# A change to a kernel

A Trainium2 kernel in raw Bass. Each change is traced through the code before it is run; then its result is given, and at the end why.

## The inputs

The reference program's inputs, by name, type and shape:

~~~text
x: float32 [64, 128, 128]
ctx_1024: float32 [64, 77, 128]
fside_BxSxS2_0: float32 [64, 128, 77]
mask_BxSxS2_ff0: float32 [64, 128, 77]
L0_attn_w_qkv: float32 [384, 128]
L0_attn_w_swiglu: float32 [256, 128]
L0_attn_w_out: float32 [128, 128]
L0_xattn_Wq: float32 [128, 128]
L0_xattn_bq: float32 [128]
L0_xattn_Wk: float32 [128, 128]
L0_xattn_bk: float32 [128]
L0_xattn_Wv: float32 [128, 128]
L0_xattn_bv: float32 [128]
L0_xattn_Wo: float32 [128, 128]
L0_xattn_bo: float32 [128]
L0_ffn_router_w: float32 [8, 128]
L0_ffn_expert_bias: float32 [8]
L0_ffn_w1: float32 [8, 256, 128]
L0_ffn_w3: float32 [8, 256, 128]
L0_ffn_w2: float32 [8, 128, 256]
L0_ffn_sw1: float32 [2, 256, 128]
L0_ffn_sw3: float32 [2, 256, 128]
L0_ffn_sw2: float32 [2, 128, 256]
L1_attn_W_in: float32 [128, 512]
L1_attn_b_in: float32 [512]
L1_attn_conv_w: float32 [256, 1, 4]
L1_attn_conv_b: float32 [256]
L1_attn_x_proj_w: float32 [256, 48]
L1_attn_dt_proj_w: float32 [16, 256]
L1_attn_dt_bias: float32 [256]
L1_attn_A_log: float32 [256, 16]
L1_attn_D_param: float32 [256]
L1_attn_W_out: float32 [256, 128]
L1_attn_b_out: float32 [128]
L1_xattn_Wq: float32 [128, 1024]
L1_xattn_bq: float32 [1024]
L1_xattn_Wk: float32 [128, 1024]
L1_xattn_bk: float32 [1024]
L1_xattn_Wv: float32 [128, 1024]
L1_xattn_bv: float32 [1024]
L1_xattn_Wo: float32 [1024, 128]
L1_xattn_bo: float32 [128]
L1_xattn_ln_gamma: float32 [128]
L1_xattn_ln_beta: float32 [128]
L1_ffn_w_gate: float32 [512, 128]
L1_ffn_w_up: float32 [512, 128]
L1_ffn_w_down: float32 [128, 512]
~~~

## The kernel

This version passes the check below. Parts that the changes do not touch are left out, as marked.

~~~python
from contextlib import ExitStack
import numpy as np
import concourse.bass as bass
from concourse import mybir
F32 = mybir.dt.float32
BF16 = mybir.dt.bfloat16
ALU = mybir.AluOpType
ACT = mybir.ActivationFunctionType
AX = mybir.AxisListType
ds = bass.ds
B, T, D = 64, 128, 128
S2 = 77
GB = 4
NG = B // GB
# ... lines 15 to 18 left out
    def __init__(self, sem, per_pass=1):
        self.sem = sem
        self.per_pass = per_pass
    def at(self, done, k):
        return done * self.per_pass + k + 1
def behind(i, n):
    return not isinstance(i, int) or i >= n
def open_signals(nc, signals, landed):
    with nc.Block() as block:
        @block.sync
        def _(sp):
            for weights in landed:
                sp.wait_ge(weights.sem, weights.value)
            for signal in signals:
                sp.sem_inc(signal.sem, 1)
# ... lines 34 to 42 left out
    def sb(self, name, shape, dt=F32):
        return self.ctx.enter_context(self.nc.sbuf_tensor(name, shape, dt))
# ... lines 45 to 64 left out
def finish_statistics(core, name):
    nc = core.nc
    half_n = D // 2
    with nc.sbuf_tensor(f"{name}_gap", [128, B], F32) as gap, nc.Block() as block:
# ... lines 69 to 73 left out
        def _(dve):
            nc.vector.tensor_tensor(gap[:, :], mean_even, mean_odd, ALU.subtract)
            nc.vector.tensor_tensor(core.mean[:, :], mean_even, mean_odd, ALU.add)
            nc.vector.tensor_tensor(core.rstd[:, :], spread_even, spread_odd, ALU.add).then_inc(folded, 1)
# ... lines 78 to 82 left out
            nc.vector.tensor_tensor(core.rstd[:, :], core.rstd[:, :], gap[:, :], ALU.add).then_inc(folded, 1)
# ... lines 84 to 92 left out
def leave(dve, nc, core, g, steps, total, stats):
    dve.wait_ge(steps.sem, steps.at(g, 1))
    for j in range(GB):
        last = nc.vector.bn_stats(stats[:, j, :], total[:, j, :])
# ... lines 97 to 99 left out
    nc.vector.tensor_copy(core.stats[:, ds(g * GB, GB), :], stats[:, :, :]).then_inc(steps.sem, 1)
# ... lines 101 to 115 left out
def phase_aft(core):
    nc = core.nc
    x = core.x
    with ExitStack() as ctx:
        def sb(name, shape, dt=F32):
            return ctx.enter_context(nc.sbuf_tensor(name, shape, dt))
# ... lines 122 to 124 left out
        def sig(name, per_pass=1):
            signals.append(Signal(ctx.enter_context(nc.semaphore(name)), per_pass))
            return signals[-1]
# ... lines 128 to 155 left out
        x_normed = sig("a_x_normed")
# ... lines 157 to 171 left out
        h_steps = sig("a_h_steps", 2)
# ... lines 173 to 209 left out
        def _(act):
            def square_x(g):
                act.wait_ge(x_in.sem, x_in.at(g, 16))
                act.wait_ge(x_normed.sem, x_normed.at(g, 0))
                for j in range(GB):
                    last = nc.scalar.activation(square[:, 0, j, :], x[:, g * GB + j, :], ACT.Square,
                                                scale=D ** -0.5, accum_out=x_ms[:, j:j + 1])
# ... lines 217 to 221 left out
            def square_qk(g):
                act.wait_ge(qkv_ready.sem, qkv_ready.at(g, 1))
                for j in range(GB):
                    nc.scalar.activation(square[:, 1, j, :], q_ps[:, j, :], ACT.Square,
                                         scale=2 * D ** -0.5, accum_out=qk_ms[:, 0, j:j + 1])
                for j in range(GB):
                    last = nc.scalar.activation(square[:, 2, j, :], k_ps[:, j, :], ACT.Square,
                                                scale=D ** -0.5, accum_out=qk_ms[:, 1, j:j + 1])
                last.then_inc(qk_squared.sem, 1)
            def exp_tanh(g):
                act.wait_ge(qk_rms.sem, qk_rms.at(g, 1))
                act.wait_ge(sums_ready.sem, sums_ready.at(g, 0))
                for j in range(GB):
                    last = nc.scalar.activation(w_kv[:, 0, j, :], k_ps[:, j, :], ACT.Exp,
                                                scale=qk_ms[:, 1, j:j + 1])
                last.then_inc(w_ready.sem, 1)
                act.wait_ge(y_steps.sem, y_steps.at(g, 0))
                for j in range(GB):
                    last = nc.scalar.activation(th_q[:, j, :], q_ps[:, j, :], ACT.Tanh,
                                                scale=qk_ms[:, 0, j:j + 1])
# ... lines 242 to 246 left out
            def tanh_g(g):
                act.wait_ge(ug_ready.sem, ug_ready.at(g, 1))
                act.wait_ge(h_steps.sem, h_steps.at(g, 0))
                nc.scalar.activation(th_g[:, :], g_ps[:, :], ACT.Tanh, scale=0.5).then_inc(th_g_ready.sem, 1)
# ... lines 251 to 265 left out
        def _(dve):
            def normalise(g):
                dve.wait_ge(x_rms.sem, x_rms.at(g, 1))
                dve.wait_ge(x_turned.sem, x_turned.at(g, 0))
                for j in range(GB):
                    last = nc.vector.tensor_scalar(xn[:, j, :], x[:, g * GB + j, :], x_ms[:, j:j + 1],
                                                   None, ALU.mult)
                last.then_inc(x_normed.sem, 1)
# ... lines 274 to 291 left out
            def hidden(g):
                dve.wait_ge(th_g_ready.sem, th_g_ready.at(g, 1))
                dve.wait_ge(o_ready.sem, o_ready.at(g, 0))
                nc.vector.scalar_tensor_tensor(th_g[:, :], th_g[:, :], 1.0, g_ps[:, :],
                                               ALU.add, ALU.mult).then_inc(h_steps.sem, 1)
                dve.wait_ge(h_steps.sem, h_steps.at(g, 1))
                nc.vector.scalar_tensor_tensor(h[:, :], th_g[:, :], 0.5, u_ps[:, :],
                                               ALU.mult, ALU.mult).then_inc(h_steps.sem, 1)
# ... lines 300 to 317 left out
        def _(pe):
            def turn_x(g):
                pe.wait_ge(x_normed.sem, x_normed.at(g, 1))
# ... lines 321 to 350 left out
            def up(g):
                pe.wait_ge(yT_ready.sem, yT_ready.at(g, 1))
                pe.wait_ge(h_steps.sem, h_steps.at(g, 0))
# ... lines 354 to 358 left out
            def down(g):
                pe.wait_ge(h_steps.sem, h_steps.at(g, 2))
# ... lines 361 to 389 left out
def phase_cross0(core):
# ... lines 391 to 395 left out
    with ExitStack() as ctx:
        def sb(name, shape, dt=F32):
            return ctx.enter_context(nc.sbuf_tensor(name, shape, dt))
# ... lines 399 to 401 left out
        def sig(name, per_pass=1):
            signals.append(Signal(ctx.enter_context(nc.semaphore(name)), per_pass))
            return signals[-1]
        shift = sb("b_shift", [128, B])
# ... lines 406 to 408 left out
        xs = sb("b_xs", [128, slots, 128])
# ... lines 410 to 429 left out
        x_normed = sig("b_x_normed")
# ... lines 431 to 450 left out
        def on(i, k):
            return not isinstance(i, int) or 0 <= i + k < B
# ... lines 453 to 478 left out
        def _(pool):
            def lower(i, s):
                pool.wait_ge(top_ready.sem, top_ready.at(i, 1))
                nc.gpsimd.tensor_tensor(p[:, s, :, :], p[:, s, :, :],
                                        top[:, s, :].unsqueeze(2).broadcast_to([128, heads, S2]),
                                        ALU.subtract).then_inc(lowered.sem, 1)
# ... lines 485 to 495 left out
            def add_bo(i, s):
                pool.wait_ge(x_normed.sem, x_normed.at(i, 1))
# ... lines 498 to 509 left out
        def _(act):
            def normalise(i, s):
                if isinstance(i, int) and i == 0:
                    act.wait_ge(prepared.sem, prepared.at(0, 1))
                if behind(i, slots):
                    act.wait_ge(x_turned.sem, x_turned.at(i - slots, 1))
                    act.wait_ge(bo_added.sem, bo_added.at(i - slots, 1))
                nc.scalar.activation(xs[:, s, :], x[:, ds(i, 1), :].rearrange("p a d -> p (a d)"), ACT.Identity,
                                     bias=shift[:, ds(i, 1)],
                                     scale=core.rstd[:, ds(i, 1)]).then_inc(x_normed.sem, 1)
# ... lines 520 to 524 left out
            def copy_q(i, s):
# ... lines 526 to 528 left out
                nc.scalar.activation(qT[:, s, :], q_ps, ACT.Identity,
                                     bias=core.w["b_bq"][:, 0:1]).then_inc(q_ready.sem, 1)
# ... lines 531 to 539 left out
            def copy_c(i, s):
# ... lines 541 to 543 left out
                nc.scalar.activation(cT[:, s, :], c_ps, ACT.Identity,
                                     bias=core.w["b_bv"][:, 0:1]).then_inc(cT_ready.sem, 1)
# ... lines 546 to 613 left out
        def _(pe):
            def turn_x(i, s):
                pe.wait_ge(x_normed.sem, x_normed.at(i, 1))
                if behind(i, 1):
                    pe.wait_ge(v_ready.sem, v_ready.at(i - 1, 1))
                nc.tensor.transpose(xT_ps, xs[:, s, :], core.ident[:, :]).then_inc(x_turned.sem, 1)
# ... lines 620 to 690 left out
def phase_moe(core):
# ... lines 692 to 696 left out
    with ExitStack() as ctx:
        def sb(name, shape, dt=F32):
            return ctx.enter_context(nc.sbuf_tensor(name, shape, dt))
# ... lines 700 to 702 left out
        def sig(name, per_pass=1):
            signals.append(Signal(ctx.enter_context(nc.semaphore(name)), per_pass))
            return signals[-1]
        xs = sb("m_xs", [128, GB, 128])
# ... lines 707 to 724 left out
        x_normed = sig("m_x_normed")
# ... lines 726 to 771 left out
        def _(dve):
            def normalise(g):
                if behind(g, 1):
                    dve.wait_ge(acc_steps.sem, acc_steps.at(g - 1, 1))
                for j in range(GB):
                    last = nc.vector.tensor_scalar(xs[:, j, :], x[:, g * GB + j, :],
                                                   core.mean[:, ds(g * GB + j, 1)],
                                                   core.rstd[:, ds(g * GB + j, 1)], ALU.subtract, ALU.mult)
                last.then_inc(x_normed.sem, 1)
            def compare(g):
# ... lines 782 to 792 left out
                nc.vector.tensor_tensor(share[:, :, :], logits[:, :, :],
                                        top[:, :].unsqueeze(2).broadcast_to([128, GB, routed]),
                                        ALU.subtract).then_inc(route_steps.sem, 1)
# ... lines 796 to 807 left out
            def weigh(g):
# ... lines 809 to 817 left out
                nc.vector.tensor_tensor(weight[:, :, :], weight[:, :, :],
                                        share_sum[:, :].unsqueeze(2).broadcast_to([128, GB, routed]),
# ... lines 820 to 829 left out
            def gather(g, d):
                dve.wait_ge(down_ready.sem, down_ready.at(g, d + 1))
                if d == 0:
                    dve.wait_ge(left_steps.sem, left_steps.at(g, 0))
                    nc.vector.tensor_tensor(acc[:, :, :].rearrange("p b d -> p (b d)"),
                                            xs[:, :, :].rearrange("p b d -> p (b d)"), o_ps[:, 0, :],
# ... lines 836 to 843 left out
            def body(g, more):
# ... lines 845 to 848 left out
                for d in range(1 + routed):
# ... lines 850 to 855 left out
                    if d == 4 and more:
                        normalise(g + 1)
# ... lines 858 to 864 left out
                nc.vector.tensor_copy(core.x[:, ds(g * GB, GB), :], acc[:, :, :]).then_inc(left_steps.sem, 1)
                dve.wait_ge(left_steps.sem, left_steps.at(g, 2))
                nc.vector.tensor_copy(core.stats[:, ds(g * GB, GB), :], stats[:, :, :]).then_inc(left_steps.sem, 1)
            normalise(0)
# ... lines 869 to 872 left out
        def _(pe):
            def turn(g):
                pe.wait_ge(x_normed.sem, x_normed.at(g, 1))
                if behind(g, 1):
                    pe.wait_ge(xT_ready.sem, xT_ready.at(g - 1, 1))
                for j in range(GB):
                    last = nc.tensor.transpose(turn_ps[:, j * 128:(j + 1) * 128], xs[:, j, :], core.ident[:, :])
# ... lines 880 to 918 left out
def phase_scan(core):
# ... lines 920 to 927 left out
    with ExitStack() as ctx:
        def sb(name, shape, dt=F32):
            return ctx.enter_context(nc.sbuf_tensor(name, shape, dt))
# ... lines 931 to 933 left out
        def sig(name, per_pass=1):
            signals.append(Signal(ctx.enter_context(nc.semaphore(name)), per_pass))
            return signals[-1]
# ... lines 937 to 942 left out
        shift = sb("s_shift", [128, B])
        xs = sb("s_xs", [128, GB, 128])
# ... lines 945 to 961 left out
        bc_dram = nc.dram_tensor("s_bc_scratch", [NG, 2 * states, GT], F32, kind="Internal").ap()
# ... lines 963 to 970 left out
        x_normed = sig("s_x_normed")
# ... lines 972 to 1002 left out
        def ahead(g, n):
            return not isinstance(g, int) or g + n < NG
        def around(eng, body):
            body(0, 0)
            with eng.Fori(1, NG - 4, 2) as g:
                body(g, 1)
                body(g + 1, 0)
            for g in range(NG - 3, NG):
# ... lines 1011 to 1014 left out
        def _(sp):
            def store_rows(g):
                sp.wait_ge(proj_copied.sem, proj_copied.at(g, 1))
                sp.dma_start(bc_dram[ds(g, 1), :, :].rearrange("a n t -> (a n) t"), bc_rows[:, :]
                             ).then_inc(bc_stored.sem, 16)
                sp.wait_ge(bc_stored.sem, bc_stored.at(g, 16))
            def load_b(g, c):
# ... lines 1022 to 1025 left out
                sp.dma_start(b_sb[:, own, :].rearrange("p n t -> p (n t)"),
                             bc_dram[ds(g, 1), own, :].rearrange("a n t -> a (n t)").broadcast_to(
                                 [128, per_chunk * GT])).then_inc(b_in[c].sem, 16)
            def load_c(g, c):
# ... lines 1030 to 1036 left out
                sp.dma_start(c_sb[:, c % 2, :, :].rearrange("p n t -> p (n t)"),
                             bc_dram[ds(g, 1), own, :].rearrange("a n t -> a (n t)").broadcast_to(
# ... lines 1039 to 1046 left out
            for g in range(NG):
                load_c(g, 2)
                if g + 1 < NG:
# ... lines 1050 to 1053 left out
                if g + 1 < NG:
# ... lines 1055 to 1059 left out
        def _(pool):
            nc.gpsimd.memset(xT[:, :, 0:taps - 1], 0.0).then_inc(cleared.sem, 1)
            nc.gpsimd.memset(dtT[:, :], 1.0).then_inc(cleared.sem, 1)
            def add_bo(g, s):
                pool.wait_ge(x_normed.sem, x_normed.at(g, 1))
                nc.gpsimd.tensor_tensor(x[:, ds(g * GB, GB), :], xs[:, :, :],
                                        core.w["s_bo"][:, :].unsqueeze(1).broadcast_to([128, GB, 128]),
                                        ALU.add).then_inc(bo_added.sem, 1)
            def fix_conv(g, s):
                pool.wait_ge(z_copied.sem, z_copied.at(g, halves))
                if isinstance(g, int) and g == 0:
                    pool.wait_ge(prepared.sem, prepared.at(0, 5))
                first = conv[:, :, :, 0:taps - 1]
                nc.gpsimd.tensor_tensor(first, first,
                                        early[:, :, :].unsqueeze(2).broadcast_to([128, halves, GB, taps - 1]),
                                        ALU.subtract).then_inc(conv_fixed.sem, 1)
# ... lines 1076 to 1100 left out
            def drive_state(g, s, n):
# ... lines 1102 to 1110 left out
                nc.gpsimd.tensor_tensor(drive[:, n % 2, :, :], du[:, s, :, :],
                                        b_sb[:, n, :].unsqueeze(1).broadcast_to([128, halves, GT]),
# ... lines 1113 to 1138 left out
        def _(act):
            nc.scalar.activation(decay_rate[:, :, :], core.w["s_A_log"][:, :, :], ACT.Exp).then_inc(rates.sem, 1)
            def normalise(g, s):
                if isinstance(g, int) and g == 0:
                    act.wait_ge(prepared.sem, prepared.at(0, 1))
                if behind(g, 1):
                    act.wait_ge(bo_added.sem, bo_added.at(g - 1, 1))
                    act.wait_ge(x_turned.sem, x_turned.at(g - 1, 1))
                for j in range(GB):
                    last = nc.scalar.activation(xs[:, j, :], x[:, g * GB + j, :], ACT.Identity,
                                                bias=shift[:, ds(g * GB + j, 1)],
                                                scale=core.rstd[:, ds(g * GB + j, 1)])
                last.then_inc(x_normed.sem, 1)
            def copy_xT(g, s):
                act.wait_ge(x_turned.sem, x_turned.at(g, 1))
                if isinstance(g, int) and g == 0:
# ... lines 1155 to 1159 left out
            def copy_conv(g, s, m):
                act.wait_ge(z_ready.sem, z_ready.at(g, m + 1))
                if isinstance(g, int) and g == 0 and m == 0:
# ... lines 1163 to 1165 left out
                nc.scalar.activation(conv[:, m, :, :].rearrange("p b t -> p (b t)"), f_ps[:, m, :], ACT.Identity,
                                     bias=conv_bias[:, m:m + 1]).then_inc(z_copied.sem, 1)
            def copy_res(g, s, m):
# ... lines 1169 to 1171 left out
                nc.scalar.activation(res[:, m, :], f_ps[:, m, :], ACT.Identity,
                                     bias=core.w["s_b_in"][:, 2 + m:3 + m]).then_inc(z_copied.sem, 1)
            def tanh_conv(g, s):
# ... lines 1175 to 1178 left out
                nc.scalar.activation(conv_sig[:, :, :], conv[:, :, :, :].rearrange("p h b t -> p h (b t)"),
                                     ACT.Tanh, scale=0.5).then_inc(conv_th.sem, 1)
            def open_conv(g, s):
                act.wait_ge(conv_th.sem, conv_th.at(g, 1))
                nc.scalar.activation(conv_sig[:, :, :], conv_sig[:, :, :], ACT.Copy, scale=0.5,
                                     bias=0.5).then_inc(conv_gate.sem, 1)
            def tanh_res(g, s):
# ... lines 1186 to 1188 left out
                nc.scalar.activation(res_sig[:, :, :], res[:, :, :], ACT.Tanh, scale=0.5).then_inc(res_th.sem, 1)
            def open_res(g, s):
                act.wait_ge(res_th.sem, res_th.at(g, 1))
                nc.scalar.activation(res_sig[:, :, :], res_sig[:, :, :], ACT.Copy, scale=0.5,
                                     bias=0.5).then_inc(res_open.sem, 1)
# ... lines 1194 to 1210 left out
            def soft_exp(g, s):
                act.wait_ge(raw_taken.sem, raw_taken.at(g, 1))
                nc.scalar.activation(soft[:, :, :], soft[:, :, :], ACT.Exp, scale=-1.0).then_inc(soft_steps.sem, 1)
            def soft_ln(g, s):
                act.wait_ge(soft_steps.sem, soft_steps.at(g, 1))
                nc.scalar.activation(soft[:, :, :], soft[:, :, :], ACT.Ln, bias=1.0).then_inc(soft_steps.sem, 1)
            def decay_state(g, s, n):
                if n == 0:
                    act.wait_ge(delta_ready.sem, delta_ready.at(g, 1))
                    if isinstance(g, int) and g == 0:
                        act.wait_ge(prepared.sem, prepared.at(0, 7))
                for m in range(halves):
# ... lines 1223 to 1226 left out
                    nc.scalar.activation(
                        decay[:, m, :, 1:], delta[:, s, m, :].rearrange("p (b t) -> p b t", t=T)[:, :, 1:],
                        ACT.Exp, scale=core.neg_rate[:, m, n:n + 1]).then_inc(decay_ready.sem, 1)
            def body(g, s):
                for n in range(states):
# ... lines 1232 to 1249 left out
                    if n == 13 and ahead(g, 3):
                        normalise(g + 3, 1 - s)
# ... lines 1252 to 1257 left out
            normalise(0, 0)
            copy_xT(0, 0)
            normalise(1, 1)
# ... lines 1261 to 1273 left out
            normalise(2, 0)
# ... lines 1275 to 1282 left out
        def _(dve):
            nc.vector.scalar_tensor_tensor(shift[:, :], core.mean[:, :], -1.0, core.rstd[:, :],
                                           ALU.mult, ALU.mult).then_inc(prepared.sem, 1)
            nc.vector.tensor_tensor(
                tap_w[:, :, :], core.w["s_w_in"][:, 0:256].unsqueeze(1).broadcast_to([128, taps, 256]),
# ... lines 1288 to 1295 left out
            nc.vector.tensor_tensor(early[:, :, :], early[:, :, :],
                                    core.w["s_b_in"][:, 0:halves].unsqueeze(2).broadcast_to(
# ... lines 1298 to 1301 left out
            nc.vector.tensor_tensor(skip_w[:, :, :], core.ident[:, :].unsqueeze(1).broadcast_to([128, halves, 128]),
                                    core.w["s_D"][:, :].unsqueeze(2).broadcast_to([128, halves, 128]),
# ... lines 1304 to 1317 left out
            def read_state(g, s, n):
# ... lines 1319 to 1327 left out
                nc.vector.tensor_tensor(read[:, n % deep, :, :], state[:, :, :],
                                        c_sb[:, n // per_chunk % 2, n % per_chunk, :].unsqueeze(1).broadcast_to(
# ... lines 1330 to 1338 left out
            def leave_group(g, s):
                dve.wait_ge(o_ready.sem, o_ready.at(g, 1))
                dve.wait_ge(bo_added.sem, bo_added.at(g, 1))
                here = x[:, ds(g * GB, GB), :].rearrange("p b d -> p (b d)")
                nc.vector.tensor_tensor(here, f1_ps, here, ALU.add).then_inc(x_steps.sem, 1)
                dve.wait_ge(x_steps.sem, x_steps.at(g, 1))
                for j in range(GB):
                    last = nc.vector.bn_stats(core.stats[:, ds(g * GB + j, 1), :].rearrange("p a s -> p (a s)"),
                                              x[:, ds(g * GB + j, 1), :].rearrange("p a d -> p (a d)"))
# ... lines 1348 to 1357 left out
            gate_y(NG - 1, 1)
            leave_group(NG - 1, 1)
        @block.tensor
        def _(pe):
            def turn(g, s):
                pe.wait_ge(x_normed.sem, x_normed.at(g, 1))
                if behind(g, 1):
                    pe.wait_ge(z_copied.sem, z_copied.at(g - 1, 3))
                for j in range(GB):
                    last = nc.tensor.transpose(f0_ps[:, j * 128:(j + 1) * 128], xs[:, j, :], core.ident[:, :])
                last.then_inc(x_turned.sem, 1)
            def project_conv(g, s, m):
                if m == 0:
                    pe.wait_ge(xT_ready.sem, xT_ready.at(g, 1))
                    if isinstance(g, int) and g == 0:
# ... lines 1373 to 1403 left out
            def skip(g, s):
                if isinstance(g, int) and g == 0:
# ... lines 1406 to 1463 left out
            project_out(NG - 1, 1)
def phase_cross1(core):
# ... lines 1466 to 1471 left out
    with ExitStack() as ctx:
        def sb(name, shape, dt=F32):
            return ctx.enter_context(nc.sbuf_tensor(name, shape, dt))
# ... lines 1475 to 1477 left out
        def sig(name, per_pass=1):
            signals.append(Signal(ctx.enter_context(nc.semaphore(name)), per_pass))
            return signals[-1]
        ctxT = sb("c_ctxT", [128, 2, S2])
        xs = sb("c_xs", [128, 2, 128])
# ... lines 1483 to 1506 left out
        x_normed = sig("c_x_normed")
# ... lines 1508 to 1528 left out
        scaled = sig("c_scaled")
# ... lines 1530 to 1536 left out
        def _(sp):
            def load(i, s):
# ... lines 1539 to 1541 left out
                sp.dma_start(ctxT[:, s, :], core.ins["ctxT"][:, ds(i, 1), :].rearrange("p a s -> p (a s)")
                             ).then_inc(loaded.sem, 16)
            load(0, 0)
            with sp.Fori(1, B - 2, 2) as i:
                load(i, 1)
                load(i + 1, 0)
            load(B - 1, 1)
        @block.gpsimd
        def _(pool):
# ... lines 1551 to 1557 left out
            def gamma_beta(i, s):
# ... lines 1559 to 1561 left out
                nc.gpsimd.tensor_tensor(total[:, :], inner[:, :], core.w["c_gamma"][:, :],
                                        ALU.mult).then_inc(scaled.sem, 1)
                pool.wait_ge(scaled.sem, scaled.at(i, 1))
                nc.gpsimd.tensor_tensor(total[:, :], total[:, :], xs_beta[:, s, :],
                                        ALU.add).then_inc(summed.sem, 1)
            def add_biases(i, s):
                pool.wait_ge(x_normed.sem, x_normed.at(i, 1))
# ... lines 1569 to 1572 left out
                nc.gpsimd.tensor_tensor(xs_bo[:, s, :], xs[:, s, :], core.w["c_bo"][:, :], ALU.add)
                nc.gpsimd.tensor_tensor(xs_beta[:, s, :], xs[:, s, :], core.w["c_beta"][:, :],
                                        ALU.add).then_inc(bo_added.sem, 1)
            def divide(i, s):
                pool.wait_ge(norm_steps.sem, norm_steps.at(i, 2))
                nc.gpsimd.tensor_tensor(p[:, s, :, :], p[:, s, :, :],
                                        norm[:, s, :].unsqueeze(2).broadcast_to([128, heads, S2]),
# ... lines 1580 to 1589 left out
        def _(act):
# ... lines 1591 to 1595 left out
            def exp(i, s):
                act.wait_ge(lowered.sem, lowered.at(i, 1))
                nc.scalar.activation(p[:, s, :, :], p[:, s, :, :], ACT.Exp, scale=dk ** -0.5).then_inc(exped.sem, 1)
# ... lines 1599 to 1630 left out
        def _(dve):
            def normalise(i, s):
                if behind(i, 2):
                    dve.wait_ge(bo_added.sem, bo_added.at(i - 1, 0))
                if behind(i, 2):
                    dve.wait_ge(x_turned.sem, x_turned.at(i - 1, 0))
                nc.vector.tensor_scalar(xs[:, s, :], x[:, i, :], core.mean[:, ds(i, 1)],
                                        core.rstd[:, ds(i, 1)], ALU.subtract,
                                        ALU.mult).then_inc(x_normed.sem, 1)
            def add_qk(i, s, n):
                if n == 0 and behind(i, 2):
                    dve.wait_ge(scored.sem, scored.at(i - 1, 0))
                dst, bias, width = ((q, "c_bq", 128), (k, "c_bk", S2))[n // 2]
                rows = slice(half * (n % 2), half * (n % 2 + 1))
                dve.wait_ge(qk_ps_ready.sem, qk_ps_ready.at(i, n + 1))
                nc.vector.tensor_tensor(
                    dst[:, s, rows, :],
                    (f1_ps, f0_ps)[n % 2][:, 0:half * width].rearrange("p (b t) -> p b t", t=width),
                    core.w[bias][:, rows].unsqueeze(2).broadcast_to([128, half, width]),
# ... lines 1650 to 1663 left out
            def lower(i, s):
# ... lines 1665 to 1667 left out
                nc.vector.tensor_tensor(
                    p[:, s, :, :].rearrange("p (r j) s -> p r j s", r=banks), scores,
                    top[:, s, :].rearrange("p (r j) -> p r j", r=banks).unsqueeze(3).broadcast_to(
                        [128, banks, per, S2]), ALU.subtract).then_inc(lowered.sem, 1)
# ... lines 1672 to 1688 left out
            def inner_norm(i, s):
                dve.wait_ge(inner_rstd.sem, inner_rstd.at(i, 1))
                nc.vector.tensor_scalar(inner[:, :], inner[:, :], inner_mv[:, 0:1], inner_mv[:, 1:2],
                                        ALU.subtract, ALU.mult).then_inc(inner_steps.sem, 1)
# ... lines 1693 to 1698 left out
            def step(i, s, stages):
                if "d" in stages:
                    inner_sum(i - 1, 1 - s)
                if "a" in stages:
                    normalise(i + 2, s)
# ... lines 1704 to 1723 left out
        def _(pe):
            def turn_x(i, s):
                pe.wait_ge(x_normed.sem, x_normed.at(i, 1))
                if behind(i, 1):
                    pe.wait_ge(v_ready.sem, v_ready.at(i - 1, 2))
                nc.tensor.transpose(f0_ps[:, 0:128], xs[:, s, :], core.ident[:, :]).then_inc(x_turned.sem, 1)
# ... lines 1730 to 1824 left out
def phase_quantised(core):
# ... lines 1826 to 1831 left out
    pairs = B // 2
    half_n = D // 2
    with ExitStack() as ctx:
        def sb(name, shape, dt=F32):
            return ctx.enter_context(nc.sbuf_tensor(name, shape, dt))
# ... lines 1837 to 1839 left out
        def sig(name, per_pass=1):
            signals.append(Signal(ctx.enter_context(nc.semaphore(name)), per_pass))
            return signals[-1]
        ones = sb("q_ones", [128, 128])
        ident16 = sb("q_ident16", [128, 128], BF16)
        w_sum = sb("q_w_sum", [128, 3])
        w_mean = sb("q_w_mean", [128, 3])
# ... lines 1847 to 1853 stand in the diff
        x_scale = sb("q_x_scale", [128, GB])
        x_back = sb("q_x_back", [128, GB, 2])
        x_scaled = sb("q_x_scaled", [128, GB, 128])
        xq = sb("q_xq", [128, GB, 128], BF16)
        xqT = sb("q_xqT", [128, GB, 128], BF16)
# ... lines 1859 to 1866 left out
        mean = sb("q_mean", [128, GB])
        gap = sb("q_gap", [128, GB])
        spread = sb("q_spread", [128, GB])
        rstd = sb("q_rstd", [128, GB])
        result = sb("q_result", [128, GB, 128])
        g_ps = ps("q_g_ps", [128, 2, inner])
        u_ps = ps("q_u_ps", [128, 2, inner])
        hT_ps = [ps(f"q_hT_ps{e}", [128, 2 * inner], BF16)[:, 0:inner] for e in range(2)]
        xT_ps = ps("q_xT_ps", [128, 2 * GB * 128], BF16)[:, 0:GB * 128]
# ... lines 1876 to 1882 stand in the diff
        kept = sig("q_kept")
        x_steps = sig("q_x_steps", 3)
        back_ready = sig("q_back_ready")
        scaled = sig("q_scaled")
        xq_ready = sig("q_xq_ready")
# ... lines 1888 to 1892 left out
        h_steps = sig("q_h_steps", 5)
        rescaled = sig("q_rescaled", 2)
        hq_ready = sig("q_hq_ready", 2)
        h_turned = sig("q_h_turned", 2)
        hT_ready = sig("q_hT_ready", 2)
        o_ready = sig("q_o_ready", 2)
# ... lines 1899 to 1905 stand in the diff
        stored = sig("q_stored", 16)
        def on(k, d, count=pairs):
            return not isinstance(k, int) or 0 <= k + d < count
        def around(eng, step):
            for g in range(-2, 2):
                step(g)
            with eng.Fori(2, NG - 2) as g:
                step(g)
            for g in range(NG - 2, NG + 2):
# ... lines 1915 to 1918 left out
        def _(sp):
            for g in range(NG):
                sp.wait_ge(result_ready.sem, result_ready.at(g, 1))
                sp.dma_start(core.out[ds(g * GB, GB), :, :].rearrange("b t d -> t b d"),
                             result[:, :, :]).then_inc(stored.sem, 16)
            sp.wait_ge(stored.sem, stored.at(NG - 1, 16))
        @block.gpsimd
# ... lines 1926 to 1933 stand in the diff
                mean_odd, spread_odd = stats[:, :, 4], stats[:, :, 5]
                pool.wait_ge(stat_ready.sem, stat_ready.at(2 * g + 1, 1))
                if behind(g, 1):
                    pool.wait_ge(centred.sem, centred.at(g - 1, 1))
                    pool.wait_ge(result_ready.sem, result_ready.at(g - 1, 1))
                nc.gpsimd.tensor_tensor(gap[:, :], mean_even, mean_odd, ALU.subtract)
                nc.gpsimd.tensor_tensor(mean[:, :], mean_even, mean_odd, ALU.add)
                nc.gpsimd.tensor_tensor(spread[:, :], spread_even, spread_odd, ALU.add).then_inc(fin_steps.sem, 1)
                pool.wait_ge(fin_steps.sem, fin_steps.at(g, 1))
                pool.sem_inc(scalar_begun.sem, 1)
                nc.gpsimd.tensor_scalar(mean[:, :], mean[:, :], 0.5, None, ALU.mult)
                nc.gpsimd.tensor_tensor(gap[:, :], gap[:, :], gap[:, :], ALU.mult).then_inc(fin_steps.sem, 1)
                pool.wait_ge(fin_steps.sem, fin_steps.at(g, 2))
                pool.sem_inc(scalar_begun.sem, 1)
# ... lines 1948 to 1951 left out
                pool.sem_inc(scalar_begun.sem, 1)
# ... lines 1953 to 1955 left out
                nc.gpsimd.tensor_tensor(rstd[:, :], spread[:, :], core.minus_half[:, 0:GB], ALU.pow)
                if behind(g, 1):
                    pool.wait_ge(stored.sem, stored.at(g - 1, 16))
                nc.gpsimd.tensor_tensor(result[:, :, :], x[:, ds(g * GB, GB), :],
                                        mean[:, :].unsqueeze(2).broadcast_to([128, GB, 128]),
                                        ALU.subtract).then_inc(centred.sem, 1)
                pool.wait_ge(centred.sem, centred.at(g, 1))
                nc.gpsimd.tensor_tensor(result[:, :, :], result[:, :, :],
                                        rstd[:, :].unsqueeze(2).broadcast_to([128, GB, 128]),
                                        ALU.mult).then_inc(result_ready.sem, 1)
# ... lines 1966 to 1988 stand in the diff
                    act.wait_ge(ones_ready.sem, ones_ready.at(0, 1))
                if behind(g, 1):
                    act.wait_ge(xq_ready.sem, xq_ready.at(g - 1, 1))
                for j in range(GB):
                    last = nc.scalar.activation(x_scaled[:, j, :], xs[:, j, :], ACT.Identity, bias=whole[:, 0:1],
                                                scale=x_scale[:, j:j + 1])
                last.then_inc(scaled.sem, 1)
# ... lines 1996 to 2001 left out
            def gate(k, g, s, e):
# ... lines 2003 to 2007 left out
                nc.scalar.activation(silu[:, e, :], g_ps[:, e, :], ACT.Silu,
                                     scale=x_back[:, 2 * s + e, 0:1]).then_inc(silu_ready.sem, 1)
            def rescale_h(k, s, e):
                act.wait_ge(h_steps.sem, h_steps.at(k, 4))
                nc.scalar.activation(h[:, s, e, :], h[:, s, e, :], ACT.Identity, bias=whole[:, 0:1],
                                     scale=h_scale[:, s, e:e + 1]).then_inc(rescaled.sem, 1)
            def copy_h(k, e):
                act.wait_ge(h_turned.sem, h_turned.at(k, e + 1))
                if behind(k, 1):
                    act.wait_ge(o_ready.sem, o_ready.at(k - 1, e + 1))
                nc.scalar.activation(hqT[:, e, :], hT_ps[e], ACT.Copy).then_inc(hT_ready.sem, 1)
# ... lines 2019 to 2044 stand in the diff
            last.then_inc(prep_steps.sem, 1)
            nc.vector.tensor_copy(ident16[:, :], core.ident[:, :])
            dve.wait_ge(sum_ready.sem, sum_ready.at(0, 1))
            nc.vector.tensor_scalar(w_mean[:, :], sum_ps, 1.0 / (D * inner), 1e-5, ALU.mult,
# ... lines 2049 to 2057 left out
            nc.vector.tensor_scalar(w_scaled[:, :, :], w_scaled[:, :, :], to_whole, 1.0, ALU.subtract,
# ... lines 2059 to 2062 left out
            def peak_x(g):
                dve.wait_ge(x_normed.sem, x_normed.at(g, 1))
                if behind(g, 1):
                    dve.wait_ge(back_ready.sem, back_ready.at(g - 1, 1))
                nc.vector.tensor_reduce(x_top[:, :], xs[:, :, :], AX.X, ALU.max,
# ... lines 2068 to 2072 left out
                if behind(g, 1):
                    dve.wait_ge(scaled.sem, scaled.at(g - 1, 1))
                nc.vector.reciprocal(x_scale[:, :], x_top[:, :]).then_inc(x_steps.sem, 1)
            def back_x(g):
# ... lines 2077 to 2080 left out
                nc.vector.tensor_tensor(x_back[:, :, :], x_top[:, :].unsqueeze(2).broadcast_to([128, GB, 2]),
                                        w_mean[:, 0:2].unsqueeze(1).broadcast_to([128, GB, 2]),
                                        ALU.mult).then_inc(back_ready.sem, 1)
            def whole_x(g):
                dve.wait_ge(scaled.sem, scaled.at(g, 1))
                if behind(g, 1):
                    dve.wait_ge(x_turned.sem, x_turned.at(g - 1, 1))
                nc.vector.tensor_scalar(xq[:, :, :], x_scaled[:, :, :], to_whole, 127.0, ALU.subtract,
                                        ALU.min).then_inc(xq_ready.sem, 1)
            def product(k, s, e):
                dve.wait_ge(silu_ready.sem, silu_ready.at(k, e + 1))
                if behind(k, 2):
                    dve.wait_ge(hq_ready.sem, hq_ready.at(k - 2, e + 1))
                nc.vector.scalar_tensor_tensor(h[:, s, e, :], u_ps[:, e, :], x_back[:, 2 * s + e, 1:2], silu[:, e, :],
                                               ALU.mult, ALU.mult).then_inc(produced.sem, 1)
                dve.wait_ge(produced.sem, produced.at(k, e + 1))
                nc.vector.tensor_reduce(h_top[:, s, e:e + 1], h[:, s, e, :], AX.X, ALU.max,
                                        apply_absolute_value=True).then_inc(h_steps.sem, 1)
            def whole_h(k, s, e):
                dve.wait_ge(rescaled.sem, rescaled.at(k, e + 1))
                if behind(k, 1):
                    dve.wait_ge(h_turned.sem, h_turned.at(k - 1, e + 1))
                nc.vector.tensor_scalar(hq[:, e, :], h[:, s, e, :], to_whole, 127.0, ALU.subtract,
                                        ALU.min).then_inc(hq_ready.sem, 1)
            def scales_h(k, s):
                dve.wait_ge(h_steps.sem, h_steps.at(k, 2))
                nc.vector.tensor_scalar(h_top[:, s, :], h_top[:, s, :], 1e-5, 1.0 / 127.0, ALU.max,
# ... lines 2108 to 2113 stand in the diff
                                        ALU.mult).then_inc(h_steps.sem, 1)
            def leave(k, g, s):
                dve.wait_ge(o_ready.sem, o_ready.at(k, 2))
                dve.wait_ge(h_steps.sem, h_steps.at(k, 5))
                dve.wait_ge(kept.sem, kept.at(g, 1))
                for e in range(2):
                    here = x[:, ds(g * GB + 2 * s + e, 1), :].rearrange("p a d -> p (a d)")
# ... lines 2121 to 2124 left out
                for e in range(2):
                    dve.wait_ge(added.sem, added.at(k, e + 1))
                    dve.sem_inc(stat_begun.sem, 1)
                    last = nc.vector.bn_stats(stats[:, 2 * s + e, :],
                                              x[:, ds(g * GB + 2 * s + e, 1), :].rearrange("p a d -> p (a d)"))
                last.then_inc(stat_ready.sem, 1)
# ... lines 2131 to 2150 stand in the diff
                        peak_x(g + 2)
            around(dve, step)
        @block.tensor
        def _(pe):
            pe.wait_ge(ones_ready.sem, ones_ready.at(0, 1))
# ... lines 2156 to 2190 left out
            def step(g):
                for s in range(2):
# ... lines 2193 to 2198 left out
                    if s == 1 and on(g, 2, NG):
# ... lines 2200 to 2204 left out
def build(nc, ins, out):
    with ExitStack() as ctx:
        core = Core(nc, ctx, ins, out)
        core.x = core.sb("x", [128, B, 128])
        core.stats = core.sb("stats", [128, B, 6])
        core.mean = core.sb("mean", [128, B])
        core.rstd = core.sb("rstd", [128, B])
        core.minus_half = core.sb("minus_half", [128, B])
        core.euler = core.sb("euler", [128, 32])
        core.ln_eps = core.sb("ln_eps", [128, 1])
        core.neg_rate = core.sb("neg_rate", [128, 2, 16])
        core.rms_eps = core.sb("rms_eps", [128, 2 * GB])
        core.folded = ctx.enter_context(nc.semaphore("folded"))
        core.rstd_ready = ctx.enter_context(nc.semaphore("rstd_ready"))
        core.w = {}
        core.landed = {phase: Landed(ctx.enter_context(nc.semaphore(f"weights_{phase}")), len(names))
                       for phase, names in WEIGHTS.items()}
# ... lines 2222 to 2241 left out
        self.sem = sem
# ... lines 2243 to 2313 left out
def kernel(**inputs):
# ... lines 2315 to 2320 left out
    out = nc.dram_tensor("out_0_dram", (B, T, D), F32, kind="ExternalOutput").ap()
# ... lines 2322 to 2324 left out
~~~

## The check

Each version is built for the chip and then run in the instruction-level simulator with its race detector on. The run must end, and the outputs must be finite and agree with the reference within bounds. A version can fail by a data race, a semaphore race, a deadlock, NaN or inf, wrong values, a read of memory that it has not written, or a refusal by the build. The simulator fills memory that was never written with NaN and refuses most reads of bytes that still belong to an earlier tile.

## Change 1, to the kernel above

~~~diff
--- before.py
+++ after.py
@@ -1847,7 +1847,6 @@
         w_scale = sb("q_w_scale", [128, 3])
         w_scaled = sb("q_w_scaled", [128, 3, inner])
         ternary = sb("q_ternary", [128, 3, inner], BF16)
-        shift = sb("q_shift", [128, B])
         whole = sb("q_whole", [128, 1])
         xs = sb("q_xs", [128, GB, 128])
         x_top = sb("q_x_top", [128, GB])
@@ -1876,7 +1875,7 @@
         o_ps = ps("q_o_ps", [128, 512])
         sum_ps = o_ps[:, 0:3]
         ones_ready = sig("q_ones_ready")
-        shift_ready = sig("q_shift_ready")
+        x_centred = sig("q_x_centred")
         prep_steps = sig("q_prep_steps", 6)
         sum_ready = sig("q_sum_ready")
         x_normed = sig("q_x_normed")
@@ -1899,7 +1898,7 @@
         added = sig("q_added", 2)
         stat_begun = sig("q_stat_begun", 2)
         stat_ready = sig("q_stat_ready")
-        scalar_begun = sig("q_scalar_begun", 7)
+        scalar_begun = sig("q_scalar_begun", 4)
         fin_steps = sig("q_fin_steps", 5)
         centred = sig("q_centred")
         result_ready = sig("q_result_ready")
@@ -1926,8 +1925,20 @@
         def _(pool):
             nc.gpsimd.memset(whole[:, :], to_whole)
             nc.gpsimd.memset(ones[:, :], 1.0).then_inc(ones_ready.sem, 1)
+            def normalise(g):
+                if behind(g, 1):
+                    pool.wait_ge(scaled.sem, scaled.at(g - 1, 1))
+                    pool.wait_ge(kept.sem, kept.at(g - 1, 1))
+                nc.gpsimd.tensor_tensor(xs[:, :, :], x[:, ds(g * GB, GB), :],
+                                        core.mean[:, ds(g * GB, GB)].unsqueeze(2).broadcast_to([128, GB, 128]),
+                                        ALU.subtract).then_inc(x_centred.sem, 1)
+                pool.wait_ge(x_centred.sem, x_centred.at(g, 1))
+                nc.gpsimd.tensor_tensor(xs[:, :, :], xs[:, :, :],
+                                        core.rstd[:, ds(g * GB, GB)].unsqueeze(2).broadcast_to([128, GB, 128]),
+                                        ALU.mult).then_inc(x_normed.sem, 1)
             def keep(g):
                 pool.wait_ge(x_normed.sem, x_normed.at(g, 1))
+                pool.sem_inc(scalar_begun.sem, 1)
                 nc.gpsimd.tensor_copy(x[:, ds(g * GB, GB), :], xs[:, :, :]).then_inc(kept.sem, 1)
             def finish(g):
                 mean_even, spread_even = stats[:, :, 1], stats[:, :, 2]
@@ -1966,23 +1977,13 @@
             def step(g):
                 for s in range(2):
                     if s == 0 and on(g, 2, NG):
+                        normalise(g + 2)
                         keep(g + 2)
                     if s == 1 and on(g, -1, NG):
                         finish(g - 1)
             around(pool, step)
         @block.scalar
         def _(act):
-            def normalise(g):
-                if isinstance(g, int) and g == 0:
-                    act.wait_ge(shift_ready.sem, shift_ready.at(0, 1))
-                if behind(g, 1):
-                    act.wait_ge(scaled.sem, scaled.at(g - 1, 1))
-                    act.wait_ge(kept.sem, kept.at(g - 1, 1))
-                for j in range(GB):
-                    last = nc.scalar.activation(xs[:, j, :], x[:, ds(g * GB + j, 1), :].rearrange("p a d -> p (a d)"),
-                                                ACT.Identity, bias=shift[:, ds(g * GB + j, 1)],
-                                                scale=core.rstd[:, ds(g * GB + j, 1)])
-                last.then_inc(x_normed.sem, 1)
             def rescale_x(g):
                 act.wait_ge(x_steps.sem, x_steps.at(g, 3))
                 if isinstance(g, int) and g == 0:
@@ -2019,26 +2020,22 @@
             def step(g):
                 for s in range(2):
                     k = 2 * g + s
-                    if on(k, 1):
-                        for e in range(2):
+                    for e in range(2):
+                        if on(k, 1):
                             gate(k + 1, g + s, 1 - s, e)
+                        if on(k, 0):
+                            rescale_h(k, s, e)
                     if on(k, 0):
-                        rescale_h(k, s, 0)
-                        rescale_h(k, s, 1)
-                    if s == 0 and on(g, 2, NG):
-                        normalise(g + 2)
+                        copy_h(k, 0)
                     if s == 1 and on(g, 2, NG):
                         rescale_x(g + 2)
                     if on(k, 0):
-                        copy_h(k, 0)
                         copy_h(k, 1)
                     if s == 1 and on(g, 2, NG):
                         copy_x(g + 2)
             around(act, step)
         @block.vector
         def _(dve):
-            nc.vector.scalar_tensor_tensor(shift[:, :], core.mean[:, :], -1.0, core.rstd[:, :],
-                                           ALU.mult, ALU.mult).then_inc(shift_ready.sem, 1)
             for n, name in enumerate(names):
                 last = nc.vector.tensor_reduce(w_sum[:, n:n + 1], core.w[name][:, :], AX.X, ALU.add,
                                                apply_absolute_value=True)
@@ -2108,6 +2105,8 @@
                                         ALU.mult).then_inc(h_steps.sem, 1)
                 dve.wait_ge(h_steps.sem, h_steps.at(k, 3))
                 nc.vector.reciprocal(h_scale[:, s, :], h_top[:, s, :]).then_inc(h_steps.sem, 1)
+            def back_h(k, s):
+                dve.wait_ge(h_steps.sem, h_steps.at(k, 3))
                 if behind(k, 2):
                     dve.wait_ge(added.sem, added.at(k - 2, 2))
                 nc.vector.tensor_tensor(h_back[:, s, :], h_top[:, s, :], w_mean[:, 2:3].broadcast_to([128, 2]),
@@ -2131,20 +2130,19 @@
             def step(g):
                 for s in range(2):
                     k = 2 * g + s
+                    for e in range(2):
+                        if on(k, 1):
+                            product(k + 1, 1 - s, e)
+                        if on(k, 0):
+                            whole_h(k, s, e)
+                    if on(k, 1):
+                        scales_h(k + 1, 1 - s)
                     if on(k, -1):
                         leave(k - 1, g - 1 + s, 1 - s)
+                    if on(k, 1):
+                        back_h(k + 1, 1 - s)
                     if s == 1 and on(g, 2, NG):
                         whole_x(g + 2)
-                    if on(k, 1):
-                        product(k + 1, 1 - s, 0)
-                    if on(k, 0):
-                        whole_h(k, s, 0)
-                    if on(k, 1):
-                        product(k + 1, 1 - s, 1)
-                    if on(k, 0):
-                        whole_h(k, s, 1)
-                    if on(k, 1):
-                        scales_h(k + 1, 1 - s)
                     if s == 0 and on(g, 1, NG):
                         back_x(g + 1)
                     if s == 0 and on(g, 2, NG):
~~~

### Trace

1. Hunks in order.
 - `q_shift` ([128, 64] F32) goes.
 - `shift_ready` becomes `x_centred`.
 - `scalar_begun` goes from 7 to 4 per pass.
 - Pool gains `normalise(g)`, which writes `xs` in two ops, and `keep` gains a `sem_inc`.
 - Pool's `step` calls `normalise(g + 2)` before `keep(g + 2)`.
 - ACT loses its `normalise`.
 - ACT's step interleaves `gate(k+1, e)` with `rescale_h(k, e)` and puts `copy_h(k, 0)` before `rescale_x`.
 - DVE loses the `shift` op.
 - `scales_h` is split, with its last op in `back_h`.
 - DVE's step runs products, `whole_h`, `scales_h`, `leave`, `back_h`, `whole_x`.

2. Does anything still need `shift` or `shift_ready`? The op that wrote `shift`, its one printed reader (the old ACT `normalise`) and the one wait all go together. `sig` appends `x_centred` to `signals`, so it is opened like the others. `at(done, k)` includes the extra 1 from `open_signals`.

3. Are the new Pool operands legal? All are SBUF F32: `x[:, ds(g*GB, GB), :]` is [128, 4, 128], and the statistics are [128, 4] broadcast to the same shape, a form that `finish` also uses. No PSUM operand appears, so the Trainium skill's GPSIMD rule against PSUM is respected. `core.mean` and `core.rstd` are not the local `mean` and `rstd` that `finish` writes, so later groups still see the original statistics.

4. Are `core.mean` and `core.rstd` ordered before Pool's read? They are written under `finish_statistics`, in its own `nc.Block()`. Weights are waited on only by SP in the block of `open_signals` and are then used by every engine, so the kernel's blocks must order engines at their end. The old ACT code also read `core.rstd` and `x` across that boundary.

5. Pool's in-place chain: the first op increments `x_centred`, and the second waits `x_centred.at(g, 1)`, which is g+2 with the opening increment. At g = 0 the value goes 1 to 2; at g = 15 it reaches 17. `keep` waits `x_normed.at(g, 1)`, so `xs` is complete before the copy, and the first op's read of `x` is complete before `keep` overwrites that slice.

6. Can `normalise(g)` overwrite `xs` too early? Its readers are `peak_x` (DVE), `rescale_x` (ACT) and `keep` (Pool). It waits `scaled.at(g-1, 1)` and `kept.at(g-1, 1)`. `scaled` follows `x_steps.at(g-1, 3)`, which `peak_x` precedes. All three readers are covered.

7. `scalar_begun`: three `pool.sem_inc` lines are printed in `finish`, and `keep` adds one, making 4. The earlier constant of 7 did not match the three printed lines; more could stand in the omitted ones. `per_pass` acts only through `at`, and no printed line waits on this signal, so the constant decides no printed wait.

8. `h_steps` after the split: per k, two reduces give 1 and 2, `scales_h` gives 3 and 4, `back_h` gives 5. `leave(k-1)` now stands between 4 and 5 of k+1, but increments nothing on `h_steps`. With k = 4, `leave(3)` waits 5·3+6 = 21; `back_h(3)` and `back_h(4)` are already issued, so the wait can be met. `rescale_h(k)` waits step 4, which still follows the reciprocal.

9. `h_back` slot: `back_h(k+1, 1-s)` overwrites the slot read by `leave(k-1, ..., 1-s)`. It waits `added.at(k-1, 2)`, and `leave(k-1)` precedes it on DVE. This is why the split is needed: left in `scales_h`, that wait would stand before the `leave` that satisfies it.

10. `h_top`: `product(k+1)` now reduces into slot 1-s before `leave(k-1)` waits for `back_h(k-1)`. Is the older read finished? In the previous step `scales_h(k)` waited `h_steps.at(k, 2)`, a count that includes `back_h(k-1)`'s increment. That orders it. For `h`, `product(k+1)` waits `hq_ready.at(k-1, e+1)`. For `h_scale`, `whole_h(k-1, ...)` already waited `rescaled`.

11. `x_back`: `product(2g+1)` still precedes `back_x(g+1)` at s = 0, and `product(2g+2)` follows at s = 1. The single buffer keeps its order.

12. First trips. Step -2, s = 0: Pool `normalise(0)` and `keep(0)`, DVE `peak_x(0)`. At s = 1: ACT `rescale_x(0)`, DVE `whole_x(0)`. Step -1: Pool `normalise(1)` waits `scaled.at(0, 1)`, already issued by ACT; DVE does `back_x(0)` and `peak_x(1)`. At s = 1, k = -1: `gate(0, e)`, `product(0, e)`, `scales_h(0)`, `back_h(0)`, `whole_x(1)`. `whole` is guarded by `ones_ready` in `rescale_x(0)`, before any `rescale_h`.

13. A cycle between ACT and DVE? Middle k: `gate(k+1, 0)`, `product(k+1, 0)`, `rescale_h(k, 0)`, `whole_h(k, 0)`, then e = 1. `rescale_h(k)` needs `scales_h(k)` from DVE's previous step. The chain moves forward.

14. A cycle through Pool? `finish(g-1)` follows `normalise(g+2)`, which needs `rescale_x(g+1)` from ACT step g-1. That needs `copy_h(2g-1, 0)` and `peak_x(g+1)`, neither of which needs `finish(g-1)` on the printed lines. `peak_x(g+2)` needs `normalise(g+2)`, behind `finish(g-2)`, whose `stat_ready` came from DVE step g-1. No ring.

15. A cycle through PE? `rescale_x(g+2)` now follows `copy_h(k, 0)`, which waits `h_turned.at(k, 1)`. If PE issued its `x` transpose for g+2 before the first `h` transpose of k, it would wait for `xq_ready`, hence `scaled`, hence that later transpose. PE's step body is largely left out. ACT's `copy_x` stands after both `copy_h` calls in both versions, which suits `h` transposes first but does not prove it. For the projection the old order is proof: ACT ran `gate(k+1)` before `rescale_x(g+2)`, so PE must project k+1 before transposing group g+2.

16. Does moving `leave(k-1)` after the products trap PE? In the old ACT queue both `gate(k+1, e)` stood before `rescale_h(k, 0)`, so the projections of k+1 had to precede PE work on k's `hq`. The output matmul for k, the one that needs `o_ps` released, comes after. No ring here.

17. Last trip, g = NG = 16, k = 32: `on(32, -1)` allows `leave(31)`, while products, `whole_h` and `back_h` are off. Pool then runs `finish(15)`, and SP waits for its store.

18. No certain fault stands. The riskiest new access is Pool's rewrite of `xs`, closed by `pool.wait_ge(scaled.sem, scaled.at(g - 1, 1))` with the `kept` wait. The remaining doubt is a deadlock if the unseen PE order is the adverse one in step 15. A pass is forecast.

Verdict before the run: it passes the check (chance of passing: 82 in 100).

### Result

The version passed the check. It also gave the right result on a Trainium2 chip.

## Why change 1 passed

A near version deadlocked:

~~~text
DeadlockException: Deadlock detected!
simulate(): machine quiescent with 9 timeline(s) still parked — deadlock:
  Core 0: DVE waits for an instruction of its own.
  The program has branches, so an instruction said to be still to come may never run.
  Core 0: DVE is stuck at I-10940 (TensorTensor, kernel.py:2110): q_added (Sem254) is 1 and must be >= 3. DVE I-10944 (TensorScalarPtr, kernel.py:2118) would add 1, but comes 2 instructions after this wait, on the same engine; 19 more instructions would add to it.
[cut]
~~~

From that version to this one:

~~~diff
--- before.py
+++ after.py
@@ -2106,4 +2106,6 @@
                 dve.wait_ge(h_steps.sem, h_steps.at(k, 3))
                 nc.vector.reciprocal(h_scale[:, s, :], h_top[:, s, :]).then_inc(h_steps.sem, 1)
+            def back_h(k, s):
+                dve.wait_ge(h_steps.sem, h_steps.at(k, 3))
                 if behind(k, 2):
                     dve.wait_ge(added.sem, added.at(k - 2, 2))
@@ -2138,4 +2140,6 @@
                     if on(k, -1):
                         leave(k - 1, g - 1 + s, 1 - s)
+                    if on(k, 1):
+                        back_h(k + 1, 1 - s)
                     if s == 1 and on(g, 2, NG):
                         whole_x(g + 2)
~~~

The place most likely to break is DVE's new order, which puts `scales_h(k + 1, 1 - s)` before `leave(k - 1, g - 1 + s, 1 - s)`. The write of `h_back` for k+1 reuses the slot that `leave(k - 1)` reads, so it must wait for `added.at(k - 1, 2)`, and `leave(k - 1)` supplies that count on the same queue. The line that keeps it right is `back_h(k + 1, 1 - s)`, placed after `leave`.

The near version kept the wait and the `h_back` write inside `scales_h`. At k = 1 it ran `scales_h(2, 0)` first and waited for `added.at(0, 2)` = 0·2 + 2 + 1 = 3, while only the opening increment had arrived. The message says this: `q_added` "is 1 and must be >= 3", and the instruction that would add 1 comes later "on the same engine". That instruction belongs to `leave(0)`.

The rule comes from the code and the message: an engine's queue cannot pass a wait whose increments stand behind it. Splitting also keeps the `h_steps` order: the reciprocal gives 4, `back_h` gives 5, and `leave(k - 1)` needs only 5(k - 1) + 6, whose last increment was issued earlier.

The trace in hindsight. The forecast was right, and step 9 decided it: it named the wait that would stand before its own `leave`, which is the near version's deadlock. Only the label in step 17 is false: `range(NG - 2, NG + 2)` runs on to g = 17, where no printed guard is met, so g = 16 is the last trip that does work and not the last trip. Recounted: step 8's 5·3 + 6 = 21 and step 5's 17 at g = 15 hold. Step 15 left a doubt on the left-out order of PE, and step 16 relied on an unseen `o_ps` release; the pass settles that neither deadlocks this version. Step 4 inferred ordering at the end of a block from unseen code, and step 7 left the omitted lines open; the pass meets no fault there. Chip success is reported by the result separately.

To carry over. When a helper is moved ahead of another on the same engine queue, check each wait inside it for increments supplied only by the helper now behind it, using the first trip on which the wait is active. Split off the waiting part if one is found.
